# A change to a kernel

A Trainium2 kernel in raw Bass. Each change is traced through the code before it is run; then its result is given, and at the end why.

## The inputs

From the reference program:

~~~python
kernel_name = 'mk_adj_preln_d2_adj_r2_4ad4a1'
~~~

The reference program's inputs, by name, type and shape:

~~~text
x: float32 [16, 512, 384]
adj: float32 [16, 512, 512]
L0_gnn_Wl: float32 [2, 384, 384]
L0_gnn_bl: float32 [2, 384]
L0_gnn_Ws: float32 [2, 384, 384]
L0_gnn_bs: float32 [2, 384]
L0_gnn_Wr: float32 [2, 384, 384]
L0_gnn_br: float32 [2, 384]
L0_gnn_ln_w: float32 [2, 384]
L0_gnn_ln_b: float32 [2, 384]
L1_gnn_W_left: float32 [2, 384, 384]
L1_gnn_W_right: float32 [2, 384, 384]
L1_gnn_W_lin: float32 [2, 384, 384]
L1_gnn_b_lin: float32 [2, 384]
L1_gnn_ln_a: float32 [2, 384]
L1_gnn_ln_b: float32 [2, 384]
~~~

## The kernel

This version passes the check below. Parts that the changes do not touch are left out, as marked.

~~~python
from contextlib import ExitStack
import concourse.bass as bass
from concourse import mybir
ALU = mybir.AluOpType
ACT = mybir.ActivationFunctionType
AX_X = mybir.AxisListType.X
F32 = mybir.dt.float32
F32R = mybir.dt.float32r
P = 128
LAYERS = 4
SOFT, EXPL, BOTH = (0, 1), (2, 3), (0, 1, 2, 3)
PLAIN, MAXED = (0,), (1,)
NORM_EPS, ATT_EPS, SOFT_EPS, EXP_EPS = 1e-5, 1e-10, 1e-12, 1e-3
# ... lines 14 to 19 left out
        nxt, none_next = (l + 1) % LAYERS, last and l == LAYERS - 1
# ... lines 21 to 36 left out
    it, earlier = it if isinstance(it, tuple) else (it, 0)
    return (it, earlier + int(turns))
class Signal:
    def __init__(self, ctx, nc, name, keys, step=1, ahead=0, lead=0):
        self.sem = ctx.enter_context(nc.semaphore(name))
        self.index = {k: n for n, k in enumerate(keys)}
        assert len(self.index) == len(keys)
        self.turn, self.step, self.ahead, self.lead = len(keys), step, ahead, lead
# ... lines 45 to 47 left out
    def at(self, it, key, back=0):
        it, earlier = it if isinstance(it, tuple) else (it, 0)
        return (it + 1) * (self.turn * self.step) + (self.index[key] + 1 - back + (self.lead - earlier) * self.turn) * self.step
def program(nc, x, adj, adj_t, wl, bl, ws, bs, wr, br, ln_w, ln_b, w_left, w_right, w_lin, b_lin, ln_a, ln_b2, norm_t, out):
    G, S, D = x.shape
    NT, NC, PAIRS = S // P, D // P, G // 2
    DX = D + 2
    SCALE = float(D) ** -0.5
# ... lines 56 to 59 left out
    def keys(section, layers, n, loop=LOOP):
        return [(b, l, i) for s, b, l in loop if s == section and l in layers for i in range(n)]
    def jobs_of(s, b, l):
        soft = l in SOFT
# ... lines 64 to 86 left out
        first = [2, 2, 3, 3][t]
        return (first if kind == "UA" else NT + 1 - first) * P
    def group_of(m, kind, t, c):
        both = m.rearrange("p (side c) s -> p side c s", side=2)
# ... lines 91 to 96 left out
        held, before = {}, {}
# ... lines 98 to 102 left out
    ROW_KEYS = [(b, l, t) for s, b, l in LOOP if l in SOFT and s in "EF" for t in ([0] if s == "E" else range(1, NT))]
    MAX_KEYS = [(b, l, t) for b, l, t in ROW_KEYS if l in MAXED]
    V_KEYS = [(b, l, i) for k, b, l, i in jobs if k == "V"]
    with ExitStack() as ctx:
        def sb(name, shape, dt=F32):
            return ctx.enter_context(nc.sbuf_tensor(name, shape, dt))
        def signal(name, k, step=1, ahead=0, lead=0):
            return Signal(ctx, nc, name, k, step, ahead, lead)
        bank = [ctx.enter_context(nc.psum_tensor(f"bank{i}", [P, 512], F32)) for i in range(8)]
        xin = [sb(f"xin{b}", [P, NT, D]) for b in range(2)]
        xs = [sb(f"x{b}", [P, NT, D]) for b in range(2)]
        adjs = [sb(f"adj{b}", [P, NT, S]) for b in range(2)]
        adjt = [sb(f"adjT{b}", [P, NT, S]) for b in range(2)]
# ... lines 116 to 119 left out
        htf = sb("hTf", [P, HRING, S])
        e = sb("e", [P, NT, S])
        upper = sb("upper", [P, NT, P])
        lower = sb("lower", [P, NT, P])
        athi = sb("attThi", [P, NT + 1, S], F32R)
        atlo = sb("attTlo", [P, NT + 1, S], F32R)
        vhi = sb("vhi", [P, 2 * NT, DX], F32R)
        vlo = sb("vlo", [P, 2 * NT, DX], F32R)
        mhi = vhi[:, :, :].rearrange("p a b -> p (a b)")[:, 0:2 * NC * S].rearrange("p (m s) -> p m s", s=S)
        mlo = vlo[:, :, :].rearrange("p a b -> p (a b)")[:, 0:2 * NC * S].rearrange("p (m s) -> p m s", s=S)
# ... lines 130 to 137 stand in the diff
        bias = sb("bias", [P, 3, D])
        gb = sb("gb", [P, 2, D])
        gbt = sb("gbT", [P, 2, 2, NC])
        ident = sb("ident", [P, P])
        m_up = sb("m_up", [P, P])
        m_lo = sb("m_lo", [P, P])
        half = sb("half", [P, 2, NT])
        stats = sb("stats", [P, NT, 6])
        xstats = sb("xstats", [P, NT, 6])
        carrier = sb("carrier", [P, 1])
# ... lines 148 to 154 stand in the diff
        adj_in = [signal(f"adj_in{b}", ["a"], 16, 1) for b in range(2)]
        adjt_in = [signal(f"adjT_in{b}", ["a"], 16, 1) for b in range(2)]
        w_in = [signal(f"w_in{s}", [1, 2, 3, 0], 16, 1) for s in range(3)]
        bias_in = [signal(f"bias_in{s}", [1, 2, 3, 0] if s == 2 else [1, 0], 16, 1) for s in range(3)]
# ... lines 159 to 161 left out
        full = {k: signal("full_" + k, ROW_KEYS if k == "U" else [(b, l, i) for kk, b, l, i in jobs if kk == k], 1,
                          {"T": NC, "U": 1}.get(k, 0))
                for k in ("T", "U", "M", "V", "HS", "D", "C", "UA", "UB")}
# ... lines 165 to 168 left out
        relu_done = signal("relu_done", keys("T", BOTH, NC), 1, NC)
        hthi_done = signal("hThi_done", keys("T", BOTH, NC), 1, NC)
        htlo_done = signal("hTlo_done", keys("T", BOTH, NC), 1, NC)
        max_done = signal("max_done", MAX_KEYS)
        nmax_done = signal("nmax_done", MAX_KEYS)
        above_done = signal("above_done", keys("E", SOFT, 2), 1, 2)
        exp_done = signal("exp_done", keys("F", BOTH, NT))
        masked_done = signal("masked_done", keys("F", SOFT, NT))
        diag_done = signal("diag_done", keys("F", SOFT, NT))
# ... lines 178 to 188 stand in the diff
        dhi_done = signal("dhi_done", keys("D", SOFT, NT + 1))
        dlo_done = signal("dlo_done", keys("D", SOFT, NT + 1))
        mhi_done = signal("mhi_done", keys("E", EXPL, 2 * NC), lead=1)
        mlo_done = signal("mlo_done", keys("E", EXPL, 2 * NC))
        adjr_done = signal("adjR_done", keys("E", (2,), 1))
        adjl_done = signal("adjL_done", keys("E", EXPL, 1))
        adjl2_done = signal("adjL2_done", keys("E", EXPL, 1))
        right_done = signal("right_done", keys("F", EXPL, NT))
        left_done = signal("left_done", keys("F", EXPL, NT))
        scores_done = signal("scores_done", keys("F", EXPL, NT))
        weighted_done = signal("weighted_done", keys("F", EXPL, NT))
# ... lines 200 to 215 stand in the diff
        affine_done = signal("affine_done", keys("R", BOTH, NT), lead=3)
        resid_done = signal("resid_done", keys("R", BOTH, NT))
        x_keys = [(b, 0 if s == "X" else 1, t) for s, b, l in LOOP if s in "XN" for t in range(NT)]
# ... lines 219 to 222 left out
        xva_done = signal("xva_done", x_one, 1, 2)
        xroot_done = signal("xroot_done", x_one, 1, 2)
        xoff_done = signal("xoff_done", x_one, 1, 2)
# ... lines 226 to 232 stand in the diff
        def e_turn(it, b, l):
            return ago(it, (b, l) == (0, 0))
        def turns(eng, run, own, split_w=None):
            for s in own:
                s.credit(eng)
            for s in AHEAD:
                run(*s, -1, None)
            if split_w:
                for s in range(3):
                    split_w(s, 0, -1)
            for s in LOOP:
                run(*s, 0, False)
            with eng.Fori(1, PAIRS - 1) as it:
                for s in LOOP:
                    run(*s, it, False)
            for s in LAST:
                run(*s, PAIRS - 1, True)
# ... lines 250 to 263 left out
        def _(sp):
# ... lines 265 to 270 left out
            def load_x(b, pair, h):
                rows = x[pair * 2 + b].rearrange("(t p) d -> p t d", p=P)
# ... lines 273 to 291 left out
            def run(s, b, l, it, last):
                nxt = (l + 1) % LAYERS
                if s == "F" and b == 0 and l in (0, 2):
                    prev = ago(it, l == 0)
                    sp.wait_ge(affine_done.sem, affine_done.at(prev, (1, 3 if l == 0 else 1, NT - 1)))
                    g_, b_ = (ln_w, ln_b) if l == 0 else (ln_a, ln_b2)
                    sp.dma_start(gb[:, 0, :], g_[1:2, :].partition_broadcast(P)).then_inc(gb_in.sem, 16)
                    sp.dma_start(gb[:, 1, :], b_[1:2, :].partition_broadcast(P)).then_inc(gb_in.sem, 16)
                if s == "F" and b == 0:
                    for w in range(3):
# ... lines 302 to 314 stand in the diff
                        sp.wait_ge(resid_done.sem, resid_done.at(it, (b, l, tiles.stop - 1)))
                        load_x(b, it + 1, h)
                if s == "R" and l == LAYERS - 1:
                    rows = out[it * 2 + b].rearrange("(t p) d -> p t d", p=P)
                    for h, tiles in enumerate(HALVES):
                        sp.wait_ge(resid_done.sem, resid_done.at(it, (b, l, tiles.stop - 1)))
                        sp.dma_start(rows[:, tiles, :], xs[b][:, tiles, :]).then_inc(stored[b].sem, 16)
# ... lines 322 to 326 left out
            with sp.Fori(1, PAIRS - 1) as it:
                for s in LOOP:
                    run(*s, it, False)
            for s in LAST:
                run(*s, PAIRS - 1, True)
            for b in range(2):
                sp.wait_ge(stored[b].sem, stored[b].at(PAIRS - 1, "o"))
        @block.tensor
        def _(pe):
            before = {False: occupants(LOOP), True: occupants(LAST)}
            def open_bank(job, it, last):
                if last is not None:
# ... lines 339 to 345 stand in the diff
            def split_product(dst, terms, ready=None):
                total = 3 * len(terms)
                k = 0
                for n, (shi, slo, rhi, rlo) in enumerate(terms):
                    if ready:
                        ready(n)
                    for a, c in ((shi, rhi), (shi, rlo), (slo, rhi)):
                        ins = pe.matmul(dst, a, c, start=(k == 0), stop=(k == total - 1))
                        k += 1
                return ins
            def wait_h(b, l, it):
                pe.wait_ge(hthi_done.sem, hthi_done.at(it, (b, l, NC - 1)))
# ... lines 358 to 361 left out
            def rows_times_w(job, b, t, s, it, last):
                dst = open_bank(job, it, last)
                cols = slice(t * P, (t + 1) * P)
                split_product(dst[:, 0:D], [(hthi[b][:, c, cols], htlo[b][:, c, cols], whi[:, s, c, :], wlo[:, s, c, :])
                                            for c in range(NC)]).then_inc(full[job[0]].sem, 1)
            def complete_scores(b, l, it):
                pe.wait_ge(above_done.sem, above_done.at(e_turn(it, b, l), (b, l, 1)))
                for t in range(1, NT):
                    dst = bank[bank_of[("U", b, l, t)]]
                    for j in range(min(t, NT - 2)):
                        ins = pe.transpose(dst[:, j * P:(j + 1) * P], (upper, lower)[j][:, t - 1 - j, :], ident[:, :])
                    ins.then_inc(full["U"].sem, 1)
            def run(s, b, l, it, last):
                soft = l in SOFT
                for job in jobs_of(s, b, l):
# ... lines 377 to 385 left out
                        ins.then_inc(full["T"].sem, 1)
# ... lines 387 to 395 left out
                            ins.then_inc(full["U"].sem, 1)
# ... lines 397 to 407 left out
                                                  for c in range(NC)]).then_inc(full["M"].sem, 1)
# ... lines 409 to 419 left out
                    if kind in ("UA", "UB"):
# ... lines 421 to 423 left out
                        cols = slice(i * P, (i + 1) * P)
                        dst = open_bank(job, it, last)
# ... lines 426 to 428 left out
                    if kind == "D":
# ... lines 430 to 434 left out
                        dst = open_bank(job, it, last)
                        for t in range(NT):
                            src = lower[:, t, :] if i == DIAG else upper[:, t, :] if t == i else e[:, t, i * P:(i + 1) * P]
                            ins = pe.transpose(dst[:, t * P:(t + 1) * P], src, ident[:, :])
                        ins.then_inc(full["D"].sem, 1)
                    if kind == "C" and soft:
                        cols = slice(i * P, (i + 1) * P)
                        dst = open_bank(job, it, last)
                        pairs = [(j, j) for j in range(i, NT)] + [(DIAG, NT + i)] + [(j, NT + j) for j in range(i)]
                        def parts_ready(k):
                            a = pairs[k][0]
                            pe.wait_ge(dhi_done.sem, dhi_done.at(it, (b, l, a)))
                            pe.wait_ge(dlo_done.sem, dlo_done.at(it, (b, l, a)))
# ... lines 448 to 457 stand in the diff
                        dst = open_bank(job, it, last)
                        def rows_ready(j):
                            pe.wait_ge(ahi_done.sem, ahi_done.at(it, (b, l, j)))
                            pe.wait_ge(alo_done.sem, alo_done.at(it, (b, l, j)))
                            pe.wait_ge(vhi_done.sem, vhi_done.at(it, (b, l, j)))
                            pe.wait_ge(vlo_done.sem, vlo_done.at(it, (b, l, j)))
                        split_product(dst[:, 0:DX], [(athi[:, j, cols], atlo[:, j, cols], linhi[:, j, :], linlo[:, j, :])
                                                     for j in range(NT)], rows_ready if i == 0 else None).then_inc(full["C"].sem, 1)
            pe.wait_ge(masks_done, 3)
            pe.wait_ge(const_done, 3)
            turns(pe, run, [*full.values(), row1_done])
        def source_of(kind, b, l, i):
            return bank[bank_of[(kind, b, l, i)]]
        @block.scalar
        def _(act):
            def split_w(s, l, it):
                act.wait_ge(w_in[s].sem, w_in[s].at(it, l))
# ... lines 475 to 482 stand in the diff
                    if last is not None and b == 1:
                        act.wait_ge(relu_done.sem, relu_done.at(ago(it, 1), (0, 0, NC - 1)))
                    if last is not None:
                        act.wait_ge(gain_done.sem, gain_done.at(ago(it, b), (b, LAYERS - 1, NT - 1)))
                src = xin[b] if ph == 0 else xs[b]
                for t in range(NT):
                    act.activation(n[:, t, :], src[:, t, :], ACT.Identity, bias=xvec["off"][:, b, ph, t:t + 1],
                                   scale=xvec["root"][:, b, ph, t:t + 1]).then_inc(xnorm_done.sem, 1)
            def normalise(b, l, it):
                act.wait_ge(off_done.sem, off_done.at(it, (b, l, 0)))
                for t in range(NT):
                    act.activation(n[:, t, :], n[:, t, :], ACT.Identity, bias=vecs["off"][:, b, l, t:t + 1],
                                   scale=vecs["rs"][:, b, l, t:t + 1]).then_inc(norm_done.sem, 1)
            def softmax_exp(b, l, t, it):
                act.wait_ge(nmax_done.sem, nmax_done.at(e_turn(it, b, l) if t == 0 else it, (b, l, t)))
                act.activation(e[:, t, :], source_of("U", b, l, t)[:, :], ACT.Exp, bias=vecs["nmax"][:, b, l, t:t + 1],
                               scale=SCALE, accum_out=vecs["esum"][:, b, l, t:t + 1]).then_inc(exp_done.sem, 1)
            def plain_exp(b, l, t, it):
                act.wait_ge(full["U"].sem, full["U"].at(e_turn(it, b, l) if t == 0 else it, (b, l, t)))
                act.activation(e[:, t, :], source_of("U", b, l, t)[:, :], ACT.Exp, scale=SCALE,
                               accum_out=vecs["esum"][:, b, l, t:t + 1]).then_inc(exp_done.sem, 1)
# ... lines 504 to 514 left out
            def run(s, b, l, it, last):
# ... lines 516 to 523 left out
                        act.wait_ge(full["T"].sem, full["T"].at(it, (b, l, c)))
# ... lines 525 to 531 left out
                            act.activation(htf[:, relu_done.index[(b, l, c)] % HRING, :], source_of("T", b, l, c)[:, :], ACT.Relu).then_inc(relu_done.sem, 1)
                if s == "E" and not soft:
                    for i in range(2 * NC):
                        act.wait_ge(full["M"].sem, full["M"].at(it, (b, l, i)))
                        act.activation(mhi[:, i, :], source_of("M", b, l, i)[:, :], ACT.Copy).then_inc(mhi_done.sem, 1)
# ... lines 537 to 540 left out
                    act.wait_ge(full["U"].sem, full["U"].at(it, (b, l, 0)))
# ... lines 542 to 570 left out
                if s == "D" and l in MAXED:
                    for i in range(NT + 1):
                        act.wait_ge(full["D"].sem, full["D"].at(it, (b, l, i)))
                        act.activation(athi[:, i, :], source_of("D", b, l, i)[:, :], ACT.Copy).then_inc(dhi_done.sem, 1)
                if s == "K":
                    if b == 1:
                        k, i = ("HS", NT - 1) if soft else ("V", NT - 1)
# ... lines 578 to 605 stand in the diff
            def weigh(b, l, t, it):
                dve.wait_ge(exp_done.sem, exp_done.at(it, (b, l, t)))
                dve.tensor_tensor(e[:, t, :], e[:, t, :], adjt[b][:, t, :], ALU.mult).then_inc(weighted_done.sem, 1)
# ... lines 609 to 621 left out
                dve.tensor_scalar(xvec["va"][:, b, ph, :], xmv[:, b, ph, :, 1], NORM_EPS, None, ALU.add).then_inc(xva_done.sem, 1)
            def row_max(b, l, t, it):
                dve.wait_ge(full["U"].sem, full["U"].at(it, (b, l, t)))
                dve.tensor_reduce(vecs["rmax"][:, b, l, t:t + 1], source_of("U", b, l, t)[:, :], AX_X, ALU.max).then_inc(max_done.sem, 1)
                dve.wait_ge(max_done.sem, max_done.at(it, (b, l, t)))
                dve.tensor_scalar(vecs["nmax"][:, b, l, t:t + 1], vecs["rmax"][:, b, l, t:t + 1], -SCALE, None,
                                  ALU.mult).then_inc(nmax_done.sem, 1)
# ... lines 629 to 633 left out
                                         vecs["diag"][:, b, l, t:t + 1]).then_inc(diag_done.sem, 1)
# ... lines 635 to 641 left out
                dve.scalar_tensor_tensor(out=xvec["off"][:, b, ph, :], in0=xmv[:, b, ph, :, 0], scalar=-1.0,
                                         in1=xvec["root"][:, b, ph, :], op0=ALU.mult, op1=ALU.mult).then_inc(xoff_done.sem, 1)
# ... lines 644 to 654 left out
            def run(s, b, l, it, last):
# ... lines 656 to 673 left out
                        dve.tensor_tensor(mlo[:, i, :], source_of("M", b, l, i)[:, :], mhi[:, i, :].bitcast(F32),
                                          ALU.subtract).then_inc(mlo_done.sem, 1)
# ... lines 676 to 681 left out
                if s == "F" and soft:
                    if l in PLAIN:
# ... lines 684 to 689 left out
                    if (b, l) == (0, 0) and not in_first(it):
                        offset_x(1, 0, x_turn(it, 1, 0))
# ... lines 692 to 708 stand in the diff
                            for tile in {NT: (0, 1), NT + 1: (2, 3)}.get(i, ()):
                                stats_x(*beside, tile, x_turn(it, *beside))
                            if i == NT + 2:
                                aggregate_x(*beside, x_turn(it, *beside))
                        if l in PLAIN and 1 <= i <= NT:
                            diagonal_parts(b, l, i - 1, it)
                        if l in PLAIN and i > NT:
                            plain_att_lo(b, l, i - NT - 1, it)
                        if l in MAXED and i >= NT:
                            diagonal_parts(b, l, i - NT, it)
# ... lines 719 to 725 stand in the diff
                    for t in range(NT):
                        lo = t * P
                        dve.wait_ge(full["UA"].sem, full["UA"].at(it, (b, l, t)))
                        if t == 0:
                            dve.wait_ge(ahi_done.sem, ahi_done.at(it, (b, l, 0), 1))
                        ua, ub = (source_of(k, b, l, t) for k in ("UA", "UB"))
                        if t == 0:
                            dve.tensor_tensor(e[:, t, 0:P], ua[:, P:2 * P], adjs[b][:, t, 0:P], ALU.mult)
                            dve.tensor_tensor(lower[:, t, :], ua[:, 0:P], upper[:, t, :], ALU.mult).then_inc(left_done.sem, 1)
                            dve.wait_ge(full["UB"].sem, full["UB"].at(it, (b, l, t)))
                            dve.tensor_tensor(e[:, t, P:S], ub[:, 0:S - P], adjs[b][:, t, P:S], ALU.mult).then_inc(right_done.sem, 1)
                        elif t < NT - 1:
# ... lines 738 to 740 left out
                            off = group_width("UB", t) - (S - lo)
# ... lines 742 to 758 left out
                if s == "H" and l in PLAIN:
                    plain_att_lo(b, l, NT - 1, it)
                    plain_att_lo(b, l, DIAG, it)
                if s == "H" and soft:
                    dve.wait_ge(bias_in[2].sem, bias_in[2].at(w_turn(it, l), l))
# ... lines 764 to 785 stand in the diff
                        dve.tensor_tensor(atlo[:, i, :], source_of("D", b, l, i)[:, :], athi[:, i, :].bitcast(F32),
                                          ALU.subtract).then_inc(dlo_done.sem, 1)
                if s == "K":
                    if soft:
# ... lines 790 to 810 stand in the diff
                    dve.wait_ge(stats_done.sem, stats_done.at(it, (b, l, NT - 1)))
                    dve.tensor_copy(carrier[:, :], stats[:, NT - 1, 0:1])
                    for t in range(NT):
# ... lines 814 to 839 stand in the diff
                    if b == 1 and none_left(l, last):
                        aggregate_x(1, 0, it)
                if s == "R" and last and (b, l) == (1, LAYERS - 1):
# ... lines 843 to 848 left out
            dve.memset(half[:, 0, :], 0.5).then_inc(const_done, 1)
            dve.memset(half[:, 1, :], -0.5).then_inc(const_done, 1)
# ... lines 851 to 858 stand in the diff
        def _(pool):
# ... lines 860 to 870 stand in the diff
                                   ALU.pow).then_inc(xroot_done.sem, 1)
            def affine(b, l, it):
                pool.wait_ge(gb_in.sem, gb_in.at(it, l))
                for t in range(NT):
                    pool.wait_ge(gain_done.sem, gain_done.at(it, (b, l, t)))
                    pool.tensor_tensor(hs[:, t, :], hs[:, t, :], gb[:, 1, :], ALU.add).then_inc(affine_done.sem, 1)
# ... lines 877 to 879 left out
            def run(s, b, l, it, last):
                soft = l in SOFT
# ... lines 882 to 885 left out
                if s == "T":
                    for c in range(NC):
                        pool.wait_ge(hthi_done.sem, hthi_done.at(it, (b, l, c)))
                        pool.tensor_tensor(htlo[b][:, c, :], htf[:, relu_done.index[(b, l, c)] % HRING, :], hthi[b][:, c, :].bitcast(F32),
                                           ALU.subtract).then_inc(htlo_done.sem, 1)
                if s == "F" and soft:
# ... lines 892 to 898 stand in the diff
                            pool.wait_ge(lower_done.sem, lower_done.at(it, (b, l, t)))
                            pool.tensor_tensor(blk, blk, m_lo[:, :], ALU.mult).then_inc(upper_done.sem, 1)
                        if l in MAXED and i < NT:
                            pool.wait_ge(masked_done.sem, masked_done.at(it, (b, l, i)))
                            pool.tensor_tensor(upper[:, i, :], diagonal(e)[i], m_up[:, :], ALU.mult).then_inc(upper_done.sem, 1)
                if s == "E" and not soft:
                    if l == 2:
                        pool.wait_ge(masked_done.sem, masked_done.at(it, (b, 1, NT - 1)))
                        for blk in diagonal(adjs[b]):
                            ins = pool.tensor_tensor(blk, blk, m_up[:, :], ALU.mult)
                        ins.then_inc(adjr_done.sem, 1)
# ... lines 910 to 912 left out
                        pool.wait_ge(full["D"].sem, full["D"].at(it, (1, 1, NT)))
                    for t, blk in enumerate(diagonal(adjt[b])):
                        ins = pool.tensor_tensor(upper[:, t, :], blk, m_up[:, :], ALU.mult)
                    ins.then_inc(adjl_done.sem, 1)
                    pool.wait_ge(adjl_done.sem, adjl_done.at(it, (b, l, 0)))
                    for t, blk in enumerate(diagonal(adjt[b])):
                        ins = pool.tensor_tensor(upper[:, t, :], blk, upper[:, t, :], ALU.subtract)
                    ins.then_inc(adjl2_done.sem, 1)
                if s == "F" and not soft:
                    for t in range(NT):
                        if t == 2 and beside:
                            root_x(*beside, it)
# ... lines 925 to 942 stand in the diff
                    if b == 1:
                        split_w(2, (l + 1) % LAYERS, it)
                if s == "R" and last and (b, l) == (1, LAYERS - 1):
# ... lines 946 to 951 left out
            for m, op, sign in ((ident, ALU.is_equal, 1), (m_up, ALU.is_gt, 1), (m_lo, ALU.is_gt, -1)):
                pool.affine_select(out=m[:, :], in_=m[:, :], compare_op=op, fill=0.0, base=0,
# ... lines 954 to 960 stand in the diff
def kernel(**inputs):
    import numpy as _np
    import concourse.bacc as _bacc
# ... lines 964 to 985 left out
~~~

## The check

Each version is built for the chip and then run in the instruction-level simulator with its race detector on. The run must end, and the outputs must be finite and agree with the reference within bounds. A version can fail by a data race, a semaphore race, a deadlock, NaN or inf, wrong values, a read of memory that it has not written, or a refusal by the build. The simulator fills memory that was never written with NaN and refuses most reads of bytes that still belong to an earlier tile.

## Change 1, to the kernel above

~~~diff
--- before.py
+++ after.py
@@ -130,8 +130,7 @@
         linhi = sb("linhi", [P, NT, DX], F32R)
         linlo = sb("linlo", [P, NT, DX], F32R)
         hs = sb("hs", [P, NT, D])
-        RING = 4
-        biased = sb("biased", [P, RING, D])
+        sums = sb("sums", [P, NT, 2])
         whi = sb("whi", [P, 3, NC, D], F32R)
         wlo = sb("wlo", [P, 3, NC, D], F32R)
         wraw = sb("wraw", [P, 3, NC, D])
@@ -148,7 +147,7 @@
         diag_scratch = sb("diag_scratch", [P, P])
         mv = sb("mv", [P, 2, LAYERS, NT, 2])
         vecs = {k: sb(k, [P, 2, LAYERS, NT]) for k in
-                ("rmax", "nmax", "esum", "dsum", "diag", "den", "rec", "rec2", "va", "vb", "root", "rs", "off")}
+                ("rmax", "nmax", "esum", "diag", "den", "rec", "va", "vb", "root", "rs", "off")}
         xmv = sb("xmv", [P, 2, 2, NT, 2])
         xvec = {k: sb("x" + k, [P, 2, 2, NT]) for k in ("va", "root", "off")}
         x_in = [[signal(f"x_in{b}_{h}", ["x"], 16, 1) for h in range(2)] for b in range(2)]
@@ -178,11 +177,11 @@
         upper_done = signal("upper_done", keys("F", SOFT, NT))
         lower_done = signal("lower_done", keys("F", SOFT, NT))
         den_done = signal("den_done", keys("H", SOFT, 1))
-        rec_done = signal("rec_done", keys("H", MAXED, 1))
-        rec2_done = signal("rec2_done", keys("H", MAXED, 1))
         ones_done = signal("ones_done", [0])
-        row_den_done = signal("row_den_done", keys("K", PLAIN, NT))
-        biased_done = signal("biased_done", V_KEYS)
+        row_den_done = signal("row_den_done", keys("K", SOFT, NT))
+        sums_done = signal("sums_done", keys("K", BOTH, NT))
+        left_bias_done = signal("left_bias_done", keys("K", SOFT, NT), lead=6)
+        right_bias_done = signal("right_bias_done", keys("K", SOFT, NT), lead=6)
         vhi_done = signal("vhi_done", V_KEYS)
         vlo_done = signal("vlo_done", V_KEYS)
         hs_done = signal("hs_done", keys("H", SOFT, NT))
@@ -200,16 +199,14 @@
         ahi_done = signal("ahi_done", keys("F", EXPL, NT), lead=2)
         alo_done = signal("alo_done", keys("F", EXPL, NT))
         rsum_done = signal("rsum_done", keys("K", EXPL, NT), lead=5)
-        rrec_done = signal("rrec_done", keys("K", EXPL, NT), lead=5)
-        ctx_done = signal("ctx_done", keys("K", SOFT, NT))
-        ectx_done = signal("ectx_done", keys("K", EXPL, NT), lead=4)
+        ctx_done = signal("ctx_done", keys("K", BOTH, NT), lead=4)
         stats_done = signal("stats_done", keys("K", BOTH, NT))
         aggr_done = signal("aggr_done", keys("K", BOTH, NT))
         va_done = signal("va_done", keys("K", BOTH, 1))
         vb_done = signal("vb_done", keys("K", SOFT, 1))
         root_done = signal("root_done", keys("K", BOTH, 1))
         eps_done = signal("eps_done", keys("K", EXPL, 1))
-        rs_done = signal("rs_done", keys("K", (1, 2, 3), 1))
+        rs_done = signal("rs_done", keys("K", EXPL, 1))
         off_done = signal("off_done", keys("K", BOTH, 1))
         norm_done = signal("norm_done", keys("K", BOTH, NT))
         gain_done = signal("gain_done", keys("R", BOTH, NT))
@@ -226,7 +223,7 @@
         xnorm_done = signal("xnorm_done", [(b, ph, t) for b, ph in z_one for t in range(NT)], 1, NT)
         whi_done = [signal(f"whi_done{s}", [1, 2, 3, 0], 1, 1) for s in range(3)]
         wlo_done = [signal(f"wlo_done{s}", [1, 2, 3, 0], 1, 1) for s in range(3)]
-        empties = {"T": relu_done, "U": exp_done, "M": mlo_done, "V": biased_done, "HS": hs_done,
+        empties = {"T": relu_done, "U": exp_done, "M": mlo_done, "V": vlo_done, "HS": hs_done,
                    "D": dlo_done, "UA": left_done, "UB": right_done}
         def w_turn(it, l):
             return ago(it, l == 0)
@@ -302,13 +299,10 @@
                         sp.wait_ge(whi_done[w].sem, whi_done[w].at(w_turn(it, l), l))
                         sp.wait_ge(wlo_done[w].sem, wlo_done[w].at(w_turn(it, l), l))
                         load_w(w, nxt, it)
-                if s == "H" and b == 1:
-                    if l in SOFT:
-                        sp.wait_ge(hs_done.sem, hs_done.at(it, (1, l, NT - 1)))
-                    else:
-                        sp.wait_ge(biased_done.sem, biased_done.at(it, (1, l, NT - 1)))
+                if s == "L" and b == 1:
+                    sp.wait_ge(ctx_done.sem, ctx_done.at(it, (1, l, NT - 1)))
                     for w in range(3):
-                        if w == 2 or nxt in SOFT:
+                        if (w == 2 or nxt in SOFT) and not (last and l == LAYERS - 1):
                             load_bias(w, nxt)
                 if s == "R" and l == 1 and not last:
                     for h, tiles in enumerate(HALVES):
@@ -339,7 +333,7 @@
                     (k, b, l, i), turn = before[last][job]
                     if (k, b, l) == ("U", 0, 0):
                         turn -= 1
-                    s = empties[k] if k != "C" else ctx_done if l in SOFT else ectx_done
+                    s = empties[k] if k != "C" else ctx_done
                     if not (k == "M" and job[0] in ("UA", "UB")):
                         pe.wait_ge(s.sem, s.at(ago(it, turn), (b, l, i)))
                 return bank[bank_of[job]]
@@ -448,10 +442,9 @@
                             if k == 0:
                                 pe.wait_ge(vhi_done.sem, vhi_done.at(it, (b, l, 2 * NT - 1)))
                                 pe.wait_ge(vlo_done.sem, vlo_done.at(it, (b, l, 2 * NT - 1)))
-                        width = DX if l in PLAIN else D
                         if i == 0 and (b, l) == (0, 0):
                             pe.wait_ge(ones_done.sem, ones_done.at(it, 0))
-                        split_product(dst[:, 0:width], [(athi[:, a, cols], atlo[:, a, cols], vhi[:, v, 0:width], vlo[:, v, 0:width])
+                        split_product(dst[:, 0:DX], [(athi[:, a, cols], atlo[:, a, cols], vhi[:, v, :], vlo[:, v, :])
                                                         for a, v in pairs], parts_ready if i == 0 else None).then_inc(full["C"].sem, 1)
                     if kind == "C" and not soft:
                         cols = slice(i * P, (i + 1) * P)
@@ -475,8 +468,8 @@
                 act.activation(whi[:, s], wraw[:, s], ACT.Copy).then_inc(whi_done[s].sem, 1)
             def value_hi(b, l, i, it):
                 dst = vhi[:, i, 0:D] if l in SOFT else linhi[:, i, 0:D]
-                act.wait_ge(biased_done.sem, biased_done.at(it, (b, l, i)))
-                act.activation(dst, biased[:, biased_done.index[(b, l, i)] % RING, :], ACT.Copy).then_inc(vhi_done.sem, 1)
+                act.wait_ge(full["V"].sem, full["V"].at(it, (b, l, i)))
+                act.activation(dst, source_of("V", b, l, i)[:, 0:D], ACT.Copy).then_inc(vhi_done.sem, 1)
             def normalise_x(b, ph, it, last):
                 act.wait_ge(xoff_done.sem, xoff_done.at(x_turn(it, b, ph), (b, ph)))
                 if ph == 0:
@@ -578,28 +571,16 @@
                         act.wait_ge(full[k].sem, full[k].at(it, (b, l, i)))
                         for w in range(3):
                             split_w(w, (l + 1) % LAYERS, it)
-                    if last and (b, l) == (1, 3):
-                        act.wait_ge(gain_done.sem, gain_done.at(it, (0, 3, NT - 1)))
-                    if not soft:
-                        for t in range(NT):
-                            act.wait_ge(rrec_done.sem, rrec_done.at(it, (b, l, t)))
-                            act.activation(n[:, t, :], source_of("C", b, l, t)[:, 0:D], ACT.Copy,
-                                           scale=vecs["rec"][:, b, l, t:t + 1]).then_inc(ectx_done.sem, 1)
                 if s == "L" and not (l in EXPL and b == 0 or l in (1, 2) and b == 1):
                     normalise(b, l, it)
             act.wait_ge(gbt_in, 16)
-            turns(act, run, [relu_done, above_done, exp_done, vhi_done, dhi_done, mhi_done, ahi_done, ectx_done, norm_done, xnorm_done, *whi_done], split_w)
+            turns(act, run, [relu_done, above_done, exp_done, vhi_done, dhi_done, mhi_done, ahi_done, norm_done, xnorm_done, *whi_done], split_w)
         @block.vector
         def _(dve):
-            def add_bias(b, l, i, it):
-                slot = i // NT if l in SOFT else 2
-                dve.wait_ge(full["V"].sem, full["V"].at(it, (b, l, i)))
-                if i % NT == 0:
-                    dve.wait_ge(bias_in[slot].sem, bias_in[slot].at(w_turn(it, l), l))
-                dve.wait_ge(vhi_done.sem, vhi_done.at(it, (b, l, i), RING))
-                dve.wait_ge(vlo_done.sem, vlo_done.at(it, (b, l, i), RING))
-                dve.tensor_tensor(biased[:, biased_done.index[(b, l, i)] % RING, :], source_of("V", b, l, i)[:, 0:D],
-                                  bias[:, slot, :], ALU.add).then_inc(biased_done.sem, 1)
+            def value_lo(b, l, i, it):
+                hi, dst = (vhi[:, i, 0:D], vlo[:, i, 0:D]) if l in SOFT else (linhi[:, i, 0:D], linlo[:, i, 0:D])
+                dve.wait_ge(vhi_done.sem, vhi_done.at(it, (b, l, i)))
+                dve.tensor_tensor(dst, source_of("V", b, l, i)[:, 0:D], hi.bitcast(F32), ALU.subtract).then_inc(vlo_done.sem, 1)
             def att_lo(b, l, t, it):
                 dve.wait_ge(ahi_done.sem, ahi_done.at(it, (b, l, t)))
                 dve.tensor_tensor(atlo[:, t, :], e[:, t, :], athi[:, t, :].bitcast(F32), ALU.subtract).then_inc(alo_done.sem, 1)
@@ -692,17 +673,17 @@
                     for t in range(1, NT if l in MAXED else 1):
                         row_max(b, l, t, it)
                     for i in range(2 * NT):
-                        add_bias(b, l, i, it)
+                        value_lo(b, l, i, it)
                         if i == 0 and (b, l) == (0, 0):
-                            dve.memset(vhi[:, :, D:DX].bitcast(F32), 1.0)
+                            for side in range(2):
+                                rows = slice(side * NT, (side + 1) * NT)
+                                dve.memset(vhi[:, rows, D + side:D + side + 1].bitcast(F32), 1.0)
+                                dve.memset(vhi[:, rows, D + 1 - side:D + 2 - side].bitcast(F32), 0.0)
                             dve.memset(vlo[:, :, D:DX].bitcast(F32), 0.0).then_inc(ones_done.sem, 1)
-                        if i < NT and l in PLAIN:
+                        if i < NT:
                             dve.wait_ge(exp_done.sem, exp_done.at(it, (b, l, i)))
-                            dve.tensor_tensor(e[:, i, :], e[:, i, :], adjt[b][:, i, :], ALU.mult).then_inc(masked_done.sem, 1)
-                        elif i < NT:
-                            dve.wait_ge(exp_done.sem, exp_done.at(it, (b, l, i)))
-                            dve.tensor_tensor_reduce(e[:, i, :], e[:, i, :], adjs[b][:, i, :], 1.0, 0.0, ALU.mult, ALU.add,
-                                                     v["dsum"][:, i:i + 1]).then_inc(masked_done.sem, 1)
+                            dve.tensor_tensor(e[:, i, :], e[:, i, :], (adjt if l in PLAIN else adjs)[b][:, i, :],
+                                              ALU.mult).then_inc(masked_done.sem, 1)
                         if guest and 1 <= i <= NT:
                             residual(guest[0], guest[1], i - 1, guest[2])
                         if beside:
@@ -719,7 +700,7 @@
                     if beside:
                         offset_x(*beside, x_turn(it, *beside))
                 if s == "F" and not soft:
-                    add_bias(b, l, 0, it)
+                    value_lo(b, l, 0, it)
                     if l == 2:
                         dve.wait_ge(adjr_done.sem, adjr_done.at(it, (b, l, 0)))
                     dve.wait_ge(adjl2_done.sem, adjl2_done.at(it, (b, l, 0)))
@@ -764,22 +745,16 @@
                     for t in range(NT):
                         dve.wait_ge(full["HS"].sem, full["HS"].at(it, (b, l, t)))
                         dve.tensor_tensor(hs[:, t, :], source_of("HS", b, l, t)[:, 0:D], bias[:, 2, :], ALU.add).then_inc(hs_done.sem, 1)
-                    if l in PLAIN:
-                        dve.wait_ge(diag_done.sem, diag_done.at(it, (b, l, NT - 1)))
-                    dve.scalar_tensor_tensor(out=v["den"], in0=v["esum"], scalar=ATT_EPS, in1=v["diag" if l in PLAIN else "dsum"],
+                    dve.wait_ge(diag_done.sem, diag_done.at(it, (b, l, NT - 1)))
+                    dve.scalar_tensor_tensor(out=v["den"], in0=v["esum"], scalar=ATT_EPS, in1=v["diag"],
                                              op0=ALU.mult, op1=ALU.add).then_inc(den_done.sem, 1)
-                if s == "H" and l in MAXED:
-                    dve.wait_ge(den_done.sem, den_done.at(it, (b, l, 0)))
-                    dve.reciprocal(v["rec"], v["den"]).then_inc(rec_done.sem, 1)
-                    dve.wait_ge(rec_done.sem, rec_done.at(it, (b, l, 0)))
-                    dve.tensor_tensor(v["rec2"], v["rec"], v["rec"], ALU.mult).then_inc(rec2_done.sem, 1)
                 if s == "H" and not soft:
-                    add_bias(b, l, 1, it)
+                    value_lo(b, l, 1, it)
                     weigh(b, l, NT - 1, it)
                     att_lo(b, l, NT - 2, it)
-                    add_bias(b, l, 2, it)
+                    value_lo(b, l, 2, it)
                     att_lo(b, l, NT - 1, it)
-                    add_bias(b, l, 3, it)
+                    value_lo(b, l, 3, it)
                 if s == "D" and l in MAXED:
                     for i in range(NT + 1):
                         dve.wait_ge(dhi_done.sem, dhi_done.at(it, (b, l, i)))
@@ -790,21 +765,35 @@
                         dve.wait_ge(hs_done.sem, hs_done.at(it, (b, l, NT - 1)))
                         dve.wait_ge(diag_done.sem, diag_done.at(it, (b, l, NT - 1)))
                         dve.wait_ge(den_done.sem, den_done.at(it, (b, l, 0)))
+                        for w in range(2):
+                            dve.wait_ge(bias_in[w].sem, bias_in[w].at(w_turn(it, l), l))
+                    else:
+                        dve.wait_ge(bias_in[2].sem, bias_in[2].at(w_turn(it, l), l))
                     for t in range(NT):
                         dve.wait_ge(full["C"].sem, full["C"].at(it, (b, l, t)))
-                        if l in PLAIN:
-                            dve.tensor_tensor(v["rec"][:, t:t + 1], source_of("C", b, l, t)[:, D:D + 1], v["den"][:, t:t + 1],
-                                              ALU.add).then_inc(row_den_done.sem, 1)
+                        c = source_of("C", b, l, t)
                         if soft:
+                            dve.tensor_copy(sums[:, t, :], c[:, D:DX]).then_inc(sums_done.sem, 1)
+                            dve.scalar_tensor_tensor(out=v["rec"][:, t:t + 1], in0=c[:, D:D + 1], scalar=v["den"][:, t:t + 1],
+                                                     in1=c[:, D + 1:DX], op0=ALU.add, op1=ALU.add).then_inc(row_den_done.sem, 1)
                             dve.scalar_tensor_tensor(out=n[:, t, :], in0=hs[:, t, :], scalar=v["diag"][:, t:t + 1],
-                                                     in1=source_of("C", b, l, t)[:, 0:D], op0=ALU.mult, op1=ALU.add).then_inc(ctx_done.sem, 1)
+                                                     in1=c[:, 0:D], op0=ALU.mult, op1=ALU.add).then_inc(ctx_done.sem, 1)
+                            dve.wait_ge(sums_done.sem, sums_done.at(it, (b, l, t)))
                             dve.wait_ge(ctx_done.sem, ctx_done.at(it, (b, l, t)))
+                            dve.scalar_tensor_tensor(out=n[:, t, :], in0=bias[:, 0, :], scalar=sums[:, t, 0:1], in1=n[:, t, :],
+                                                     op0=ALU.mult, op1=ALU.add).then_inc(left_bias_done.sem, 1)
+                            dve.wait_ge(left_bias_done.sem, left_bias_done.at(it, (b, l, t)))
+                            dve.scalar_tensor_tensor(out=n[:, t, :], in0=bias[:, 1, :], scalar=sums[:, t, 1:2], in1=n[:, t, :],
+                                                     op0=ALU.mult, op1=ALU.add).then_inc(right_bias_done.sem, 1)
+                            dve.wait_ge(right_bias_done.sem, right_bias_done.at(it, (b, l, t)))
                         else:
-                            dve.tensor_scalar(v["den"][:, t:t + 1], source_of("C", b, l, t)[:, D:D + 1], ATT_EPS, None,
-                                              ALU.add).then_inc(rsum_done.sem, 1)
-                            dve.wait_ge(rsum_done.sem, rsum_done.at(it, (b, l, t)))
-                            dve.reciprocal(v["rec"][:, t:t + 1], v["den"][:, t:t + 1]).then_inc(rrec_done.sem, 1)
-                            dve.wait_ge(ectx_done.sem, ectx_done.at(it, (b, l, t)))
+                            dve.tensor_copy(sums[:, t, 0:1], c[:, D:D + 1]).then_inc(sums_done.sem, 1)
+                            dve.tensor_scalar(v["den"][:, t:t + 1], c[:, D:D + 1], ATT_EPS, EXP_EPS,
+                                              ALU.add, ALU.mult).then_inc(rsum_done.sem, 1)
+                            dve.wait_ge(sums_done.sem, sums_done.at(it, (b, l, t)))
+                            dve.scalar_tensor_tensor(out=n[:, t, :], in0=bias[:, 2, :], scalar=sums[:, t, 0:1], in1=c[:, 0:D],
+                                                     op0=ALU.mult, op1=ALU.add).then_inc(ctx_done.sem, 1)
+                            dve.wait_ge(ctx_done.sem, ctx_done.at(it, (b, l, t)))
                         dve.bn_stats(stats[:, t, :], n[:, t, :]).then_inc(stats_done.sem, 1)
                         if b == 1 and none_left(l, last):
                             stats_x(1, 0, t, it)
@@ -814,26 +803,20 @@
                         dve.bn_aggr(mv[:, b, l, t, :], stats[:, t, :]).then_inc(aggr_done.sem, 1)
                     dve.wait_ge(aggr_done.sem, aggr_done.at(it, (b, l, NT - 1)))
                     mean, var = mv[:, b, l, :, 0], mv[:, b, l, :, 1]
-                    if l in PLAIN:
+                    if soft:
                         dve.wait_ge(row_den_done.sem, row_den_done.at(it, (b, l, NT - 1)))
                         dve.scalar_tensor_tensor(out=v["va"], in0=v["rec"], scalar=SOFT_EPS, in1=v["rec"],
                                                  op0=ALU.mult, op1=ALU.mult).then_inc(va_done.sem, 1)
                         dve.wait_ge(va_done.sem, va_done.at(it, (b, l, 0)))
                         dve.tensor_tensor(v["vb"], var, v["va"], ALU.add).then_inc(vb_done.sem, 1)
                         dve.wait_ge(root_done.sem, root_done.at(it, (b, l, 0)))
-                    elif soft:
-                        dve.tensor_tensor(v["va"], var, v["rec2"], ALU.mult).then_inc(va_done.sem, 1)
-                        dve.wait_ge(va_done.sem, va_done.at(it, (b, l, 0)))
-                        dve.tensor_scalar(v["vb"], v["va"], SOFT_EPS, None, ALU.add).then_inc(vb_done.sem, 1)
-                        dve.wait_ge(root_done.sem, root_done.at(it, (b, l, 0)))
-                        dve.tensor_tensor(v["rs"], v["root"], v["rec"], ALU.mult).then_inc(rs_done.sem, 1)
                     else:
                         dve.tensor_scalar(v["va"], var, float(D) / (D - 1), None, ALU.mult).then_inc(va_done.sem, 1)
+                        dve.wait_ge(rsum_done.sem, rsum_done.at(it, (b, l, NT - 1)))
                         dve.wait_ge(root_done.sem, root_done.at(it, (b, l, 0)))
-                        dve.tensor_scalar(v["vb"], v["root"], EXP_EPS, None, ALU.add).then_inc(eps_done.sem, 1)
+                        dve.tensor_tensor(v["vb"], v["root"], v["den"], ALU.add).then_inc(eps_done.sem, 1)
                         dve.wait_ge(eps_done.sem, eps_done.at(it, (b, l, 0)))
                         dve.reciprocal(v["rs"], v["vb"]).then_inc(rs_done.sem, 1)
-                    if l not in PLAIN:
                         dve.wait_ge(rs_done.sem, rs_done.at(it, (b, l, 0)))
                     dve.scalar_tensor_tensor(out=v["off"], in0=mean, scalar=-1.0, in1=v["rs"],
                                              op0=ALU.mult, op1=ALU.mult).then_inc(off_done.sem, 1)
@@ -851,8 +834,8 @@
             dve.memset(linhi[:, :, D:DX].bitcast(F32), 1.0).then_inc(const_done, 1)
             dve.memset(linlo[:, :, D:DX].bitcast(F32), 0.0).then_inc(const_done, 1)
             dve.wait_ge(masks_done, 3)
-            turns(dve, run, [hthi_done, max_done, nmax_done, masked_done, diag_done, lower_done, den_done, rec_done, rec2_done, biased_done, ones_done, row_den_done,
-                             hs_done, dlo_done, mlo_done, right_done, left_done, weighted_done, gain_done, alo_done, rsum_done, rrec_done, ctx_done,
+            turns(dve, run, [hthi_done, max_done, nmax_done, masked_done, diag_done, lower_done, den_done, vlo_done, sums_done, left_bias_done, right_bias_done, ones_done, row_den_done,
+                             hs_done, dlo_done, mlo_done, right_done, left_done, weighted_done, gain_done, alo_done, rsum_done, ctx_done,
                              stats_done, aggr_done, va_done, vb_done, eps_done, rs_done, off_done, resid_done,
                              xstats_done, xaggr_done, xva_done, xoff_done])
         @block.gpsimd
@@ -860,11 +843,6 @@
             def split_w(s, l, it):
                 pool.wait_ge(whi_done[s].sem, whi_done[s].at(it, l))
                 pool.tensor_tensor(wlo[:, s], wraw[:, s], whi[:, s].bitcast(F32), ALU.subtract).then_inc(wlo_done[s].sem, 1)
-            def value_lo(b, l, i, it):
-                hi, dst = (vhi[:, i, 0:D], vlo[:, i, 0:D]) if l in SOFT else (linhi[:, i, 0:D], linlo[:, i, 0:D])
-                pool.wait_ge(vhi_done.sem, vhi_done.at(it, (b, l, i)))
-                pool.tensor_tensor(dst, biased[:, biased_done.index[(b, l, i)] % RING, :], hi.bitcast(F32),
-                                   ALU.subtract).then_inc(vlo_done.sem, 1)
             def root_x(b, ph, it):
                 pool.wait_ge(xva_done.sem, xva_done.at(it, (b, ph)))
                 pool.tensor_tensor(xvec["root"][:, b, ph, :], xvec["va"][:, b, ph, :], half[:, 1, :],
@@ -892,7 +870,6 @@
                     for i in range(2 * NT):
                         if i == 2 * NT - 1 and beside:
                             root_x(*beside, x_turn(it, *beside))
-                        value_lo(b, l, i, it)
                         if l in PLAIN and 1 <= i <= NT:
                             t, blk = i - 1, diagonal(e)[i - 1]
                             pool.wait_ge(diag_done.sem, diag_done.at(it, (b, l, t)))
@@ -925,18 +902,13 @@
                         blk = diagonal(e)[t]
                         pool.wait_ge(right_done.sem, right_done.at(it, (b, l, t)))
                         pool.tensor_tensor(blk, blk, lower[:, t, :], ALU.add).then_inc(scores_done.sem, 1)
-                        if t == 0:
-                            value_lo(b, l, 0, it)
-                if s == "H" and not soft:
-                    for t in range(1, NT):
-                        value_lo(b, l, t, it)
                 if s == "K":
                     if b == 1:
                         split_w(0, (l + 1) % LAYERS, it)
                         split_w(1, (l + 1) % LAYERS, it)
                     src = vb_done if soft else va_done
                     pool.wait_ge(src.sem, src.at(it, (b, l, 0)))
-                    pool.tensor_tensor(vecs["rs" if l in PLAIN else "root"][:, b, l, :], vecs["vb" if soft else "va"][:, b, l, :],
+                    pool.tensor_tensor(vecs["rs" if soft else "root"][:, b, l, :], vecs["vb" if soft else "va"][:, b, l, :],
                                        half[:, 1 if soft else 0, :], ALU.pow).then_inc(root_done.sem, 1)
                     if b == 1 and none_left(l, last):
                         root_x(1, 0, it)
@@ -954,7 +926,7 @@
                                    pattern=[[sign, P]], channel_multiplier=-sign).then_inc(masks_done, 1)
             pool.wait_ge(masks_done, 3)
             pool.wait_ge(const_done, 4)
-            turns(pool, run, [htlo_done, upper_done, vlo_done, adjr_done, adjl_done, adjl2_done, scores_done,
+            turns(pool, run, [htlo_done, upper_done, adjr_done, adjl_done, adjl2_done, scores_done,
                               root_done, affine_done, xroot_done, *wlo_done], split_w)
 _NAMES = ["L0_gnn_Wl", "L0_gnn_bl", "L0_gnn_Ws", "L0_gnn_bs", "L0_gnn_Wr", "L0_gnn_br", "L0_gnn_ln_w", "L0_gnn_ln_b",
           "L1_gnn_W_left", "L1_gnn_W_right", "L1_gnn_W_lin", "L1_gnn_b_lin", "L1_gnn_ln_a", "L1_gnn_ln_b"]
~~~

### Trace

1. Hunks in order.
- `biased` and `RING` go. `sums` [P, NT, 2] comes.
- `dsum` and `rec2` leave `vecs`.
- `rec_done`, `rec2_done` and `biased_done` go. `row_den_done` widens to SOFT. `sums_done`, `left_bias_done` and `right_bias_done` are new.
- `rrec_done` and `ectx_done` go. `ctx_done` covers BOTH with lead 4. `rs_done` shrinks to EXPL.
- `empties["V"]` becomes `vlo_done`, and C banks are freed by `ctx_done`.
- SP: bias loads move from H to L, behind `ctx_done`.
- PE: the soft C product always takes DX columns.
- ACT: `value_hi` reads the V bank directly, and the explicit context copy goes.
- DVE: `value_lo` replaces `add_bias`. The ones columns are split by side, the masked product is unified, and bias enters in K through row sums.
- Pool: `value_lo` goes, and `rs` is made by pow for both soft layers.

2. V bank release. ACT waits `full["V"]`, reads the bank and increments `vhi_done`. DVE waits `vhi_done`, reads the bank and increments `vlo_done`. The PE reopens the bank on `vlo_done`, so both reads precede the overwrite. The two engines also read one after the other, so they do not collide on the bank. For i=0, i=1 and i=2*NT-1 the key (b, l, i) matches on both sides.

3. Can vhi be overwritten while the PE still reads it? ACT no longer waits `biased_done`, but `full["V"]` comes from a PE matmul queued behind the earlier C or M consumers. The skill page on TensorE states that matmuls complete in program order. That protects both vhi and vlo.

4. Ones columns. Rows 0..NT-1 get (1, 0) and rows NT..2NT-1 get (0, 1): `D + side` is one, `D + 1 - side` is zero. The pairs `(j, j)` with j >= i give column D the left sum. `(DIAG, NT + i)` and `(j, NT + j)` give column D+1 the right sum. `mhi` overlays the same bytes in layers 2 and 3, but the columns are rewritten at (0, 0), before layers 0 and 1 use them. The PE waits `ones_done` at (0, 0). Layer 1 reads the same columns before `mhi` is filled for layer 2, as it does the vhi values.

5. Arithmetic. (AV + s·bias) equals A(V + bias) with s the row sum, so left and right bias are right for both sides, and the diagonal term keeps `hs`, which already holds bias 2. In explicit layers `ctx` becomes unnormalised: std scales with den, hence `root + den*EXP_EPS`, and `rs` is its reciprocal. `va` in soft layers is `rec*SOFT_EPS*rec`, with `rec` now the denominator. Both match the old form scaled by den.

6. The line `in0=c[:, D:D + 1], scalar=v["den"]..., in1=c[:, D + 1:DX]` has two PSUM tensor inputs. The Trainium skill, on the PSUM page, says a VectorE instruction may take one PSUM tensor input; with two, the second is read as zeros and no error is reported. What would that do to the result? `rec` would lose the right sum. It enters only as SOFT_EPS*rec*rec, with SOFT_EPS 1e-12, so the effect on the output may be tiny. A build check could refuse the form, but the page states a silent effect and no refusal. This is an illegal operand and stays open as a second fault.

7. `sums` hazards. DVE copies `sums[:, t, :]`, increments `sums_done`, then waits it before the scalar reads. Each update of n increments its own signal, and DVE waits that before the next read: ctx, left, right, then bn_stats. In explicit layers `sums_done` is waited before use, and `rsum_done` at NT-1 is waited before `v["den"]` is read.

8. n in explicit layers. ACT wrote it behind a gain wait in the last turn; now DVE writes it. The gain readers are on DVE too; Pool's `affine` waits `gain_done`, and DVE waits `affine_done` in the residual of the same tiles, so those reads are known complete. The PE transposes of n stand before the C matmuls in PE's queue, and DVE waits `full["C"]`, so this write is ordered.

9. Bias loads. SP at `s == "L" and b == 1` does `sp.wait_ge(ctx_done.sem, ctx_done.at(it, (1, l, NT - 1)))` and then `load_bias(w, nxt)` for w = 2, and for w = 0, 1 if nxt is soft. By layer:
- l=0, nxt=1: all three slots are loaded.
- l=1, nxt=2: only slot 2, last read in H for `hs`, before `ctx_done`. Ordered.
- l=2, nxt=3: slot 2, read by the instruction that increments `ctx_done`. Ordered.
- l=3, nxt=0: slot 2 as before. Slots 0 and 1 were last read in layer 1. Ordered.

10. Is l=0 ordered? The DVE queue for (1, 0), t = NT-1 = 3 runs:
- STT on `hs` and c, `.then_inc(ctx_done.sem, 1)`;
- wait `sums_done` and `ctx_done`;
- STT with `in0=bias[:, 0, :]`, increments `left_bias_done`;
- wait `left_bias_done`;
- STT with `in0=bias[:, 1, :]`, increments `right_bias_done`.

`ctx_done` reaches SP's value before the two bias reads start. SP then issues DMAs that write `bias[:, 0, :]` and `bias[:, 1, :]` with the values of layer 1. No printed wait of SP names `left_bias_done`, `right_bias_done` or `stats_done`. The body of `load_bias` is in left-out lines, so any wait inside it is unseen; previously the call site carried the waits.

11. Could an earlier SP wait cover it? The printed ones name `affine_done`, `whi_done`, `wlo_done` and `resid_done`, at sections F and R. The splits for weights 0 and 1 of layer 1 run in K (1, 0) on ACT and Pool without waiting for the right bias. The next R, of layer 1, comes after L of (1, 0). Nothing printed orders the reads at t=3 before the DMA write. The DMA's first-byte latency may keep values right in time, but that is no order.

12. Remaining places. The bias readers in K wait `bias_in` of their layer. The skipped load at `last and l == LAYERS - 1` has no reader. The credit lists of DVE and ACT match the signals added and removed. SBUF shrinks.

13. Weighing. The release of `bias` slots 0 and 1 at l=0 is taken one or two DVE reads too early, in every pair. The detector should report an unordered DMA write against a VectorE read. The two-PSUM operand is the rival: if the build refuses it, that would be met first, but the page describes silence. The forecast is a data race on `bias`.

Verdict before the run: it fails with a data race (chance of passing: 9 in 100).

### Result

The version was refused by the build.

~~~text
ValueError: I-9315: both tensor inputs of this Vector instruction are in PSUM, and the engine takes the second as zeros. Copy one of them to SBUF first
  line 956, in kernel: r = _run(nc, [arrays], core_ids=[0])
~~~

## Trying a fix

Step 6 found the operand that I-9315 refuses: `in0` and `in1` of the `row_den_done` instruction both lie in `c`. The right sum can come from `sums`, after `sums_done`. Separately, steps 9 to 11 found SP's early bias load; waiting on `stats_done` closes it.

~~~diff
--- before.py
+++ after.py
@@ -301,5 +301,5 @@
                         load_w(w, nxt, it)
                 if s == "L" and b == 1:
-                    sp.wait_ge(ctx_done.sem, ctx_done.at(it, (1, l, NT - 1)))
+                    sp.wait_ge(stats_done.sem, stats_done.at(it, (1, l, NT - 1)))
                     for w in range(3):
                         if (w == 2 or nxt in SOFT) and not (last and l == LAYERS - 1):
@@ -775,6 +775,7 @@
                         if soft:
                             dve.tensor_copy(sums[:, t, :], c[:, D:DX]).then_inc(sums_done.sem, 1)
+                            dve.wait_ge(sums_done.sem, sums_done.at(it, (b, l, t)))
                             dve.scalar_tensor_tensor(out=v["rec"][:, t:t + 1], in0=c[:, D:D + 1], scalar=v["den"][:, t:t + 1],
-                                                     in1=c[:, D + 1:DX], op0=ALU.add, op1=ALU.add).then_inc(row_den_done.sem, 1)
+                                                     in1=sums[:, t, 1:2], op0=ALU.add, op1=ALU.add).then_inc(row_den_done.sem, 1)
                             dve.scalar_tensor_tensor(out=n[:, t, :], in0=hs[:, t, :], scalar=v["diag"][:, t:t + 1],
                                                      in1=c[:, 0:D], op0=ALU.mult, op1=ALU.add).then_inc(ctx_done.sem, 1)
~~~

The instruction now has one PSUM tensor input, and its SBUF input is complete before the read. `stats_done` follows the wait on `right_bias_done`, so every bias read in K precedes SP's load. No tensor, signal or increment is added, and the new wait counts an increment earlier in the DVE queue. The remaining risk is a later fault that the build refusal hid, likely in the lead counts or the left-out code. Chance of passing: 77 in 100.

The patched version passed the check.

The run confirms that the build accepts the kernel and that the check passes; the patched version was not run on a chip. The patch cures the refusal and keeps the whole change. The denominator sum now waits for the copy into `sums`, which it must, because it reads that copy. The bias load waits for `bn_stats` as well, a little more order than the bias reads need. Neither hunk was run alone, so the need for the `stats_done` wait is not proven.

## Why change 1 failed

The deciding rule is on the PSUM page of the Trainium skill: a VectorE instruction may take at most one tensor input from PSUM. The build enforces it here. Pointer scalars do not count, and `v["den"]` lies in SBUF anyway. Before the change the plain layer added one PSUM column to `v["den"]`, so a single input came from PSUM, and the maxed layer formed `v["den"]` without the C bank.

On a chip. The build refuses this version, so no program exists and nothing reaches a chip.

The trace in hindsight. Step 6 found the instruction and the rule, and allowed that a build check could refuse the form, but weighed it as a silent effect. A refusal precedes any simulation, so step 13's forecast of a data race was wrong: the detector never ran. Step 6's estimate of a tiny numeric effect never came into play.

Step 3 leans on the order of PE jobs, which is not printed, so it closes less than it claims.

The race of steps 9 to 11 would be a separate fault. No run showed it, and the body of `load_bias` is not printed. `ctx_done` at t = NT-1 precedes the last reads of `bias[:, 0, :]` and `bias[:, 1, :]`, and the printed SP lines hold nothing else that orders `load_bias(w, nxt)` in layer 0.

To carry over. For each VectorE instruction that a change writes or alters, trace each tensor input to its memory and count those in PSUM, pointer scalars and the inputs of the `MATCH_VALUE_LOAD` + `FIND_INDEX_8` and `MATCH_VALUE_LOAD` + `MATCH_REPLACE_8` pairs aside; two is an operand fault that the build refuses, so rank it ahead of any race.
